# A change to a kernel

A Trainium2 kernel in raw Bass. Each change is traced through the code before it is run; then its result is given, and at the end why.

## The inputs

The reference program's inputs, by name, type and shape:

~~~text
L0_attn_x: float32 [4, 2048, 512]
L0_attn_W_kv_down: float32 [512, 128]
L0_attn_W_k_up: float32 [128, 512]
L0_attn_W_v_up: float32 [128, 512]
L0_attn_W_q: float32 [512, 512]
L0_attn_W_q_rope: float32 [512, 32]
L0_attn_W_k_rope: float32 [128, 32]
L0_attn_W_o: float32 [512, 512]
L0_ffn_W_r: float32 [512, 512]
L0_ffn_W_k: float32 [512, 512]
L0_ffn_W_v: float32 [512, 512]
L0_ffn_mu_r: float32 [512]
L0_ffn_mu_k: float32 [512]
L0_c: float32 [4, 512]
L0_wmod: float32 [512, 3072]
~~~

## The kernel

This version passes the check below. Parts that the changes do not touch are left out, as marked.

~~~python
from contextlib import ExitStack
import concourse.bass as bass
from concourse import mybir
F32 = mybir.dt.float32
F32R = mybir.dt.float32r
ALU = mybir.AluOpType
ACT = mybir.ActivationFunctionType
AX_X = mybir.AxisListType.X
P = 128
NB, T, D = 4, 2048, 512
NH, HD, DR = 16, 32, 32
DC = 128
CH = 512
NCH = NB * T // CH
TCH = T // CH
NC = D // P
TB = CH // P
GH = P // HD
# ... lines 19 to 22 left out
MASKED = -1e30
def as_f32(ap):
    return ap.bitcast(F32)
def waits(eng, *pairs):
    pairs = [(sem, v if isinstance(v, int) else eng.snap(v)) for sem, v in pairs]
    for sem, v in pairs:
        eng.wait_ge(sem, v)
def wait_alone(eng, sem, value, mark):
    eng.wait_ge(sem, value)
    eng.sem_inc(mark, 1)
def three_pass(mm, out, stat, mov, first=True, last=True):
    mm(out, stat[0], mov[0], start=first, stop=False)
    mm(out, stat[1], mov[0], start=False, stop=False)
    return mm(out, stat[0], mov[1], start=False, stop=last)
def setup(nc, keep, dram, scratch, prj):
    with ExitStack() as ctx:
        sb = lambda n, s, d: ctx.enter_context(nc.sbuf_tensor("mod_" + n, s, d))
        sem = lambda n: ctx.enter_context(nc.semaphore("mod_" + n))
# ... lines 41 to 46 left out
        ps_col = ctx.enter_context(nc.psum_tensor("mod_ps_col", [P, 4, NC, NB], F32))
        ps_row = ctx.enter_context(nc.psum_tensor("mod_ps_row", [NB, 6, D], F32))
        c_in, w_in = sem("c_in"), [sem(f"w_in{part}") for part in range(6)]
# ... lines 50 to 55 left out
        def _(sp):
            for c in range(NC):
                sp.dma_start(c_t[:, c, :], dram["c"][:, c * P:(c + 1) * P].rearrange("b p -> p b"), allow_slow_non_contiguous=True).then_inc(c_in, 16)
            for part in COLUMN_PARTS + GATE_PARTS:
                cols = slice(part * D, (part + 1) * D)
                sp.dma_start(wmod[:, :, cols], dram["wmod"].rearrange("(c p) n -> p c n", p=P)[:, :, cols]).then_inc(w_in[part], 16)
# ... lines 62 to 66 left out
        def _(act):
            act.wait_ge(c_in, 16 * NC)
            nc.scalar.activation(e_t[:], c_t[:], ACT.Exp, scale=-1.0).then_inc(e_done, 1)
            act.wait_ge(prj["w_in"], 16 * WEIGHT_LOADS)
# ... lines 71 to 73 left out
        def _(pool):
            pool.memset(keep["ident_f"][:], 0.0).then_inc(fill, 1)
            pool.memset(keep["mask_qk"][:], 0.0).then_inc(fill, 1)
# ... lines 77 to 82 left out
        def _(dve):
# ... lines 84 to 96 left out
            dve.tensor_tensor(s_t[:], c_t[:], e_t[:], ALU.mult).then_inc(s_ready, 1)
            for i, part in enumerate(COLUMN_PARTS):
                dve.wait_ge(row_ready, i + 1)
                dve.tensor_copy(rows[:, i, :], ps_row[:, part, :]).then_inc(rows_ready, 1)
# ... lines 101 to 111 left out
            dve.scalar_tensor_tensor(out=gate[:], in0=gabs[:], scalar=0.25, in1=graw[:],
                                     op0=ALU.max, op1=ALU.mult).then_inc(gate_ready, 1)
            for i, (raw, (hi, lo)) in enumerate(prj["weights"]):
                dve.wait_ge(w_hi, i + 1)
                dve.tensor_tensor(lo[:], raw[:], as_f32(hi[:]), ALU.subtract).then_inc(w_lo, 1)
        @block.tensor
        def _(pe):
            pe.wait_ge(s_ready, 1)
            for part in COLUMN_PARTS + GATE_PARTS:
                pe.wait_ge(w_in[part], 16)
                for c in range(NC):
                    mm = pe.matmul(ps_row[:, part, :], s_t[:, c, :], wmod[:, c, part * D:(part + 1) * D],
                                   start=(c == 0), stop=(c == NC - 1))
                mm.then_inc(row_ready, 1)
            pe.wait_ge(filled, 2)
            for i in range(4):
                pe.wait_ge(rows_ready, i + 1)
                for c in range(NC):
                    mm = pe.transpose(ps_col[:, i, c, :], rows[:, i, c * P:(c + 1) * P], keep["ident_f"][0:NB, 0:NB])
                mm.then_inc(col_ready, 1)
# ... lines 132 to 135 left out
def load_projection(sp, dram, prj):
    w_in, x_v = prj["w_in"], dram["x"].rearrange("b (t m p) d -> (b t) p m d", m=TB, p=P)
    sp.dma_start(prj["x_sb"][:], x_v[0]).then_inc(prj["x_in"], 16)
# ... lines 139 to 141 left out
    sp.dma_start(qrraw[:, :, 0:DR], qr).then_inc(w_in, 16)
    sp.dma_start(qrraw[:, :, DR:DR + DR // 2], qr[:, :, DR // 2:]).then_inc(w_in, 16)
    sp.dma_start(qrraw[:, :, DR + DR // 2:], qr[:, :, 0:DR // 2]).then_inc(w_in, 16)
    sp.dma_start(wraw[:], dram["w_q"].rearrange("(c p) n -> p c n", p=P)).then_inc(w_in, 16)
    sp.dma_start(krraw[:, 0:DR], dram["w_kr"]).then_inc(w_in, 16)
    sp.dma_start(krraw[:, DR:DR + DR // 2], dram["w_kr"][:, DR // 2:]).then_inc(w_in, 16)
    sp.dma_start(krraw[:, DR + DR // 2:], dram["w_kr"][:, 0:DR // 2]).then_inc(w_in, 16)
    sp.dma_start(upraw[:, 0, :], dram["w_kup"]).then_inc(w_in, 16)
    sp.dma_start(upraw[:, 1, :], dram["w_vup"]).then_inc(w_in, 16)
    sp.dma_start(prj["rot_tab"][:], dram["rope"][0]).then_inc(prj["tab_in"], 16)
def projection_buffers(nc, ctx):
    sb = lambda n, s, d: ctx.enter_context(nc.sbuf_tensor("prj_" + n, s, d))
    pair = lambda n, s: (sb(n + "_hi", s, F32R), sb(n + "_lo", s, F32R))
    weights = [(sb(n + "_raw", s, F32), pair(n, s)) for n, s in (
        ("w_down", [P, NC, DC]), ("w_qr", [P, NC, 2 * DR]), ("w_q", [P, NC, D]), ("w_kr", [P, 2 * DR]), ("w_up", [P, 2, D]))]
    prj = {"weights": weights, "x_sb": sb("x_sb", [P, TB, D], F32),
           "rot_tab": sb("rot_tab", [2 * DR, CH], F32)}
    for n in ("w_in", "x_in", "tab_in"):
        prj[n] = ctx.enter_context(nc.semaphore("prj_" + n))
    return prj
def projection(nc, keep, dram, scratch, prj, ops):
    with ExitStack() as ctx:
        sb = lambda n, s, d: ctx.enter_context(nc.sbuf_tensor("prj_" + n, s, d))
        sem = lambda n: ctx.enter_context(nc.semaphore("prj_" + n))
        pair = lambda n, s: (sb(n + "_hi", s, F32R), sb(n + "_lo", s, F32R))
        w_down, w_qr, w_q, w_kr, w_up = (w for raw, w in prj["weights"])
        x_sb, rot_tab, x_in, tab_in = (prj[n] for n in ("x_sb", "rot_tab", "x_in", "tab_in"))
# ... lines 169 to 171 left out
        rstd = sb("rstd", [P, TB], F32)
        xn, up_raw = prj["weights"][2][0], prj["weights"][4][0]
        h_f = sb("h_f", [P, NC, CH], F32)
        h = pair("h", [P, NC, CH])
# ... lines 176 to 182 stand in the diff
        ps = ctx.enter_context(nc.psum_tensor("prj_ps_proj", [P, 4, CH], F32))
        bn_done, mv_done, veps_done, rstd_done = sem("bn_done"), sem("mv_done"), sem("veps_done"), sem("rstd_done")
        xn_ready, t_ready, hf_ready = sem("xn_ready"), sem("t_ready"), sem("hf_ready")
        hhi_ready, hlo_ready = sem("hhi_ready"), sem("hlo_ready")
# ... lines 187 to 193 stand in the diff
        USES = [len(range(s, NGRP, 4)) for s in range(4)]
        HI = {g: i + 1 for i, g in enumerate(g for g in GRP if g not in ("qr", "kr") and g[0] != "v")}
        def was_taken(g, n):
            i = IDX[g]
            return taken[i % 4], USES[i % 4] * n + i // 4 + 2
        def bank_free(g, n):
            i = IDX[g]
            return taken[i % 4], USES[i % 4] * n + i // 4 + 1
        def ready(g, n):
            return grp_ready, NGRP * n + IDX[g] + 1
        sp_mark, dve_mark = sem("sp_mark"), sem("dve_mark")
        block = ctx.enter_context(nc.Block())
        @block.sync
        def _(sp):
# ... lines 208 to 213 left out
            def body(n, load_x, load_tab):
                if load_x:
                    wait_alone(sp, xn_ready, TB * (n + 1) + TB, sp_mark)
                    sp.dma_start(x_sb[:], x_v[n + 2]).then_inc(x_in, 16)
                wait_alone(sp, hi_ready, len(HI) * n + HI["q3"], sp_mark)
                sp.dma_start(to["q_hi"][n], as_f32(q[0][:])).then_inc(st_q, 16)
                wait_alone(sp, *was_taken("q3", n), sp_mark)
                wait_alone(sp, *was_taken("q2", n), sp_mark)
                wait_alone(sp, *was_taken("q1", n), sp_mark)
                wait_alone(sp, *was_taken("q0", n), sp_mark)
                sp.dma_start(to["q_lo"][n], as_f32(q[1][:])).then_inc(st_q, 16)
                wait_alone(sp, rot_hi, 2 * n + 2, sp_mark)
                if load_tab:
                    sp.dma_start(rot_tab[:], dram["rope"][n + 1]).then_inc(tab_in, 16)
                for j in range(2):
                    sp.dma_start(to_r[0][j][n], as_f32(rot[0][:, j, :])).then_inc(st_r, 16)
                wait_alone(sp, rot_lo, 2 * n + 2, sp_mark)
                for j in range(2):
                    sp.dma_start(to_r[1][j][n], as_f32(rot[1][:, j, :])).then_inc(st_r, 16)
                wait_alone(sp, hi_ready, len(HI) * n + HI["k3"], sp_mark)
                sp.dma_start(to["k_hi"][n], as_f32(k[0][:])).then_inc(st_k, 16)
                for g in ("k3", "k2", "k1", "k0"):
                    wait_alone(sp, *was_taken(g, n), sp_mark)
                sp.dma_start(to["k_lo"][n], as_f32(k[1][:])).then_inc(st_k, 16)
                for g in ("v0", "v1", "v2", "v3"):
                    wait_alone(sp, *was_taken(g, n), sp_mark)
                sp.dma_start(to_v[n], v_sb[:]).then_inc(st_v, 16)
            load_q_a, load_q_b, load_k_a, _, load_v, _ = operand_loads(sp, scratch, ops)
            early = [lambda: load_k_a(0, 0), lambda: load_q_a(0, 0), lambda: load_k_a(0, 1), lambda: load_q_a(0, 1),
                     lambda: load_k_a(0, 2), lambda: load_k_a(0, 3), lambda: [load_v(0, j) for j in range(TCH)],
                     lambda: load_q_b(0, 0)]
            for n in range(NCH):
# ... lines 246 to 253 stand in the diff
                dve.sem_inc(t, 1)
            def layernorm(n):
                dve.wait_ge(x_in, 16 * n + 16)
# ... lines 257 to 262 left out
                dve.tensor_scalar(veps[:], mv[:, :, 1], EPS, None, ALU.add).then_inc(veps_done, 1)
            def normalise(n, reuse):
# ... lines 265 to 267 left out
                for m in range(TB):
                    dve.tensor_scalar(xn[:, m, :], x_sb[:, m, :], mv[:, m, 0:1], rstd[:, m:m + 1],
                                      ALU.subtract, ALU.mult).then_inc(xn_ready, 1)
            def modulate(n, reuse):
                for c in range(NC):
                    dve.wait_ge(t_ready, NC * n + c + 1)
                    if reuse:
                        dve.wait_ge(hlo_ready, NC * n - NC + c + 1)
                    dve.tensor_scalar(h_f[:, c, :], ps_t[:, c, :], keep["mod"][:, 1, c, bass.ds(n, 1)],
                                      keep["mod"][:, 0, c, bass.ds(n, 1)], ALU.mult, ALU.add).then_inc(hf_ready, 1)
            def rotate(g, j, n, reuse):
                if j == 0:
# ... lines 280 to 302 stand in the diff
                low_q(0)
                rotate("kr", 1, n, reuse)
# ... lines 305 to 318 stand in the diff
            body(0, True, False)
            for n in range(1, NCH - 1):
                body(n, True, True)
            body(NCH - 1, False, True)
        @block.scalar
        def _(act):
            for s in (st_q, st_k, st_v, st_r):
                act.sem_inc(s, 1)
            def split_h(n, c, reuse):
                if reuse and c == 0:
                    act.wait_ge(*ready("q3", n - 1))
                act.wait_ge(hf_ready, NC * n + c + 1)
                act.copy(h[0][:, c, :], h_f[:, c, :]).then_inc(hhi_ready, 1)
            def high_part(g, dst, n, store, per):
                act.wait_ge(*ready(g, n))
                if store is not None:
                    act.wait_ge(store, per * n + 1)
                act.copy(dst, ps[:, IDX[g] % 4, :]).then_inc(hi_ready, 1)
            def take_v(m, n):
                act.wait_ge(*ready(f"v{m}", n))
                act.wait_ge(st_v, 16 * n + 1)
                b = IDX[f"v{m}"] % 4
                act.copy(v_sb[:, :, m, :], ps[:, b, :].rearrange("p (g c) -> p g c", g=NG)).then_inc(taken[b], 1)
            def rotary_high(j, n):
                act.wait_ge(rot_sum, 2 * n + j + 1)
                act.wait_ge(st_r, 64 * n + 1)
                act.copy(rot[0][:, j, :], rot_f[:, j, :]).then_inc(rot_hi, 1)
            def body(n, nxt):
# ... lines 347 to 358 left out
                for c in range(NC):
                    if nxt:
# ... lines 361 to 363 left out
                    action()
            for c in range(NC):
                split_h(0, c, False)
# ... lines 367 to 372 stand in the diff
                pool.wait_ge(veps_done, n + 1)
                pool.tensor_tensor(rstd[:], veps[:], keep["minus_half"][:], ALU.pow).then_inc(rstd_done, 1)
            def low_h(n):
                for c in range(NC):
                    pool.wait_ge(hhi_ready, NC * n + c + 1)
                    pool.tensor_tensor(h[1][:, c, :], h_f[:, c, :], as_f32(h[0][:, c, :]), ALU.subtract).then_inc(hlo_ready, 1)
            def low_rotary(j, n):
                pool.wait_ge(rot_hi, 2 * n + j + 1)
                pool.tensor_tensor(rot[1][:, j, :], rot_f[:, j, :], as_f32(rot[0][:, j, :]), ALU.subtract).then_inc(rot_lo, 1)
            def body(n, nxt):
                if nxt:
# ... lines 384 to 394 left out
        def _(pe):
            mm = pe.matmul
            def transposes(n, reuse):
                pe.wait_ge(xn_ready, TB * n + TB)
                if reuse:
                    pe.wait_ge(hf_ready, NC * n)
                for c in range(NC):
                    for m in range(TB):
                        last = pe.transpose(ps_t[:, c, m * P:(m + 1) * P], xn[:, m, c * P:(c + 1) * P], keep["ident_f"][:])
                    last.then_inc(t_ready, 1)
            def over_channels(g, w, lo_col, width, n):
                pe.wait_ge(*bank_free(g, n))
                for c in range(NC):
                    if IDX[g] == 0:
                        pe.wait_ge(hlo_ready, NC * n + c + 1)
                    last = three_pass(mm, ps[0:width, IDX[g] % 4, :],
                                      [a[:, c, lo_col:lo_col + width] for a in w], [a[:, c, :] for a in h],
                                      first=(c == 0), last=(c == NC - 1))
                last.then_inc(grp_ready, 1)
# ... lines 414 to 419 stand in the diff
                over_channels("c", w_down, 0, DC, n)
                over_channels("qr", w_qr, 0, 2 * DR, n)
# ... lines 422 to 438 stand in the diff
            body(NCH - 1, False)
STEPS = [TB * (j + 1) for j in range(TCH)]
FIRST = [sum(STEPS[:j]) for j in range(TCH)]
# ... lines 442 to 444 left out
MBANKS = 3
# ... lines 446 to 450 left out
def sums_made():
    made, read_by = [], {}
    for j, owners in enumerate(SHARE_OF):
        mine = [i for i, o in enumerate(owners) if o == "G"]
        if j == 0:
            made.append((j, "head"))
        for n, i in enumerate(mine):
            if n:
                made.append((j, i))
            read_by[j, i] = len(made) + (n == 0)
# ... lines 461 to 466 stand in the diff
    for s in due:
        j = max(j for j in range(TCH) if FIRST[j] <= s)
        own += GH * step_width(s) * (2 if SHARE_OF[j][s - FIRST[j]] == "T" else 1)
    return own / CH + GH * any(FIRST[j] == (2 * m) % NSTEP for j in range(TCH))
PIECE, CLOSING = 2.8, 19
def deal(items, pairs):
# ... lines 473 to 484 left out
    assert sum(map(len, out.values())) == len(items)
    return out
def maximum_plan():
    plan = {t: [] for t in range(NU * NSTEP + 1)}
    half = NSTEP // 2
# ... lines 490 to 496 stand in the diff
            spans = [(sum((part[p] for p in order), []), range(half * u - half + 12, half * u + 11))]
        for items, pairs in spans:
            for t, some in deal(items, pairs).items():
                plan[t] += some
    for t in range(NU * NSTEP - 1, -1, -1):
        for it in plan[t]:
            if it[2] != "turn" and it[1:] == max_pieces(it[1])[-1]:
                plan[t + 1].append((*it[:2], "turn"))
    return plan
def operands(nc, ctx):
    sb = lambda n, s, d: ctx.enter_context(nc.sbuf_tensor("att_" + n, s, d))
    sems = lambda n: [ctx.enter_context(nc.semaphore(f"att_{n}{j}")) for j in range(TCH)]
# ... lines 509 to 515 stand in the diff
        names = ("w_o", "w_r", "w_v", "w_k", "att")
        return {n: ctx.enter_context(nc.sbuf_tensor("raw_" + n, [P, NC, D], F32)) for n in names}
def late_operands(nc, ctx, ops):
    sb = lambda n: ctx.enter_context(nc.sbuf_tensor("att_" + n, [P, GH, CH], F32R))
    ops["q_a"].append(sb("q_a2"))
    ops["k_next"] = sb("k_next")
    ops["w_in"] = [ctx.enter_context(nc.semaphore(f"ffn_w_in_{a}")) for a in "orkv"]
    ops["att_in"] = ctx.enter_context(nc.semaphore("ffn_att_in"))
def operand_loads(sp, scratch, ops, k_b=None, kb_in=None):
    heads = {a: scratch[a].rearrange("n (h r) t -> n r h t", h=GH) for a in ("q_hi", "q_lo", "k_hi", "k_lo")}
    def rotary(a, i):
        return scratch[a][i % NCH][:, None, :].broadcast_to([DR, GH, CH])
    def load_q_a(u, j):
        i = TCH * u + j
        for row, src in ((0, heads["q_hi"][i]), (HD, rotary("qr_hi", i)),
                         (2 * HD, heads["q_hi"][i]), (3 * HD, rotary("qr_hi", i))):
            sp.dma_start(as_f32(ops["q_a"][j][row:row + HD, :, :]), src).then_inc(ops["q_in"][j], 16)
    def load_q_b(u, j):
        i = TCH * u + j
        for row, src in ((0, heads["q_lo"][i]), (HD, rotary("qr_lo", i))):
            sp.dma_start(as_f32(ops["q_b"][j][row:row + HD, :, :]), src).then_inc(ops["qb_in"][j], 16)
    def load_k_a(u, j):
        i = TCH * u + j
        for row, src in ((0, heads["k_hi"][i]), (HD, rotary("kr_hi", i)),
                         (2 * HD, heads["k_lo"][i]), (3 * HD, rotary("kr_lo", i))):
            sp.dma_start(as_f32(ops["k_a"][row:row + HD, :, j * CH:(j + 1) * CH]), src).then_inc(ops["k_in"][j], 16)
    def load_k_b(u, j):
        i = TCH * u + j
        for row, src in ((0, heads["k_hi"][i]), (HD, rotary("kr_hi", i))):
            sp.dma_start(as_f32(k_b[row:row + HD, :, j * CH:(j + 1) * CH]), src).then_inc(kb_in[j], 16)
    def load_v(u, j):
        sp.dma_start(ops["v"][:, j, :, :], scratch["v"][TCH * u + j]).then_inc(ops["v_in"][j], 16)
    return load_q_a, load_q_b, load_k_a, load_k_b, load_v, (heads, rotary)
def attention(nc, keep, scratch, ops, dram):
    with ExitStack() as ctx:
        sb = lambda n, s, d: ctx.enter_context(nc.sbuf_tensor("att_" + n, s, d))
        sem = lambda n: ctx.enter_context(nc.semaphore("att_" + n))
        k_a, v = ops["k_a"], ops["v"]
        k_b = sb("k_b", [2 * HD + 1, GH, T], F32R)
        ops["q_a"].append(sb("q_a3", [P, GH, CH], F32R))
        ops["q_b"] += [sb(f"q_b{j}", [2 * HD + 1, GH, CH], F32R) for j in range(1, TCH)]
        q_a, q_b = ops["q_a"], ops["q_b"]
# ... lines 558 to 566 stand in the diff
        ps_d = ctx.enter_context(nc.psum_tensor("att_ps_d", [P, CH], F32))
# ... lines 568 to 574 stand in the diff
        sum_added = sem("sum_added")
        o_copied = sem("o_copied")
        closed = sem("closed")
        rden_ready = sem("rden_ready")
# ... lines 579 to 589 stand in the diff
        LAST = [it for it in ORDER if it[1:] == max_pieces(it[1])[-1]]
        def from_next(item):
            u, j, *_, kc = item
            return u > 0 and j < TCH - 1 and kc == 0
        assert NSTEP % RING == 0
        MADE, READ_BY = sums_made()
        def heads_ready(u, s, hh):
            return GH * (NSTEP * u + s) + hh + 1 + SBANKS
# ... lines 598 to 612 left out
        sp_mark, pool_mark = sem("sp_mark"), sem("pool_mark")
        block = ctx.enter_context(nc.Block())
        @block.sync
        def _(sp):
# ... lines 617 to 620 left out
            def load_k_next(u):
                i = TCH * u
                for row, src in ((0, heads["k_hi"][i]), (HD, rotary("kr_hi", i)),
                                 (2 * HD, heads["k_lo"][i]), (3 * HD, rotary("kr_lo", i))):
                    sp.dma_start(as_f32(k_next[row:row + HD, :, :]), src).then_inc(kn_in, 16)
            def place_max(u, j):
                wait_alone(sp, piece_taken, turned(u, j), sp_mark)
                sp.dma_start(as_f32(q_b[j][2 * HD:2 * HD + 1, :, :]).rearrange("o h (r t) -> o (h r) t", t=P),
                             as_f32(neg_max[:, j, :])).then_inc(m_in[j], 16)
            def store_o(u, j):
                wait_alone(sp, o_ready, TCH * u + j + 2, sp_mark)
                sp.dma_start(scratch["o"][TCH * u + j], o_sb[j % 2][:]).then_inc(o_stored, 16)
            def load_weight(i):
                name = ("w_o", "w_r", "w_k", "w_v")[i]
                sp.dma_start(ops["raw"][name][:], dram[name].rearrange("(c p) n -> p c n", p=P)).then_inc(ops["w_in"][i], 16)
            def load_for_last_stage(j):
                wait_alone(sp, scores_ready, GH * (NSTEP * (NU - 1) + FIRST[j] + STEPS[j]), sp_mark)
                if j == 0:
                    wait_alone(sp, o_stored, 16 * (TCH * (NU - 2)), sp_mark)
                    sp.dma_start(ops["raw"]["att"][:], scratch["o"].rearrange("(g n) p t -> n p g t", g=NG)[0]).then_inc(ops["att_in"], 16)
# ... lines 641 to 644 left out
            def body(u, nxt):
                if u:
                    store_o(u - 1, TCH - 1)
                if nxt:
                    load_k_next(u + 1)
                    wait_alone(sp, scores_ready, GH * (NSTEP * u + STEPS[0]), sp_mark)
# ... lines 651 to 655 left out
                if nxt:
                    wait_alone(sp, scores_ready, GH * (NSTEP * u + FIRST[1] + STEPS[1]), sp_mark)
# ... lines 658 to 662 left out
                if nxt:
                    wait_alone(sp, scores_ready, GH * (NSTEP * u + FIRST[2] + STEPS[2]), sp_mark)
# ... lines 665 to 668 left out
                if nxt:
                    for c in range(TCH - 1):
                        wait_alone(sp, scores_ready, GH * (NSTEP * u + FIRST[TCH - 1] + TB * (c + 1)), sp_mark)
                        load_k_a(u + 1, c)
                        load_k_b(u + 1, c)
                        wait_alone(sp, pv_done, NSTEP * u + FIRST[TCH - 1] + TB * (c + 1) + RING, sp_mark)
# ... lines 675 to 677 left out
                    wait_alone(sp, scores_ready, GH * (NSTEP * u + NSTEP), sp_mark)
                    place_max(u + 1, 1)
                    load_k_a(u + 1, TCH - 1)
                    load_q(u + 1, TCH - 1)
                    load_k_b(u + 1, TCH - 1)
                    wait_alone(sp, pv_done, NSTEP * (u + 1) + RING, sp_mark)
                    load_v(u + 1, TCH - 1)
# ... lines 685 to 691 stand in the diff
            for u in range(NU):
                body(u, u + 1 < NU)
            store_o(NU - 1, TCH - 1)
            sp.wait_ge(o_stored, 16 * NU * TCH)
        @block.scalar
        def _(act):
            act.sem_inc(probs_ready, SBANKS)
            def place_first_max(j):
                act.wait_ge(piece_taken, turned(0, j))
                act.dma_start(as_f32(q_b[j][2 * HD:2 * HD + 1, :, :]).rearrange("o h (r t) -> o (h r) t", t=P),
                              as_f32(neg_max[:, j, :])).then_inc(m_in[j], 16)
            act.sem_inc(o_copied, 1)
# ... lines 704 to 709 stand in the diff
                        act.wait_ge(pv_done, t + 1)
                        if owner(t - RING) != "T":
                            act.wait_ge(sum_added, summed(*STEP_OF[t - RING]))
                    act.activation(probs[t % RING][:, hh, c0:CH], ps_s[(GH * t + hh) % SBANKS][:, c0:CH], ACT.Exp,
# ... lines 714 to 723 stand in the diff
                if t == STEPS[0] - 1:
                    place_first_max(1)
                if t in CLOSE_AT:
                    take_output(*CLOSE_AT[t])
        @block.vector
        def _(dve):
            dve.sem_inc(o_ready, 1)
            dve.sem_inc(rden_ready, TB)
            def maxima(items):
                for item in items:
                    j, seq, bank = item[1], PLACE[item], PLACE[item] % MBANKS
                    dve.wait_ge(piece_ready, seq + 1)
                    if item[2] == "turn":
                        dve.tensor_scalar(neg_max[:, j, :], ps_m[0:GH * TB, bank, 0:P], -1.0, None,
                                          ALU.mult).then_inc(piece_taken, 1)
                        continue
                    _, _, hh, r, kc = item
                    top = piece_max[:, j, hh * TB + r, kc:kc + 1]
                    if kc < j:
                        dve.tensor_reduce(top, ps_m[:, bank, :], AX_X, ALU.max).then_inc(piece_taken, 1)
                    else:
                        width = (r + 1) * P
                        dve.tensor_tensor_reduce(ps_m[:, bank, 0:width], ps_m[:, bank, 0:width], keep["mask_qk"][:, CH - width:CH],
                                                 1.0, MASKED, ALU.add, ALU.max, top).then_inc(piece_taken, 1)
                    if item in LAST:
                        dve.wait_ge(piece_taken, seq + 1)
                        dve.tensor_reduce(row_max[:, j, :], piece_max[:, j, :, 0:j + 1], AX_X, ALU.max).then_inc(max_ready, 1)
# ... lines 751 to 755 left out
            def normalise(u, j):
                waits(dve, (rden_ready, TB * (TCH * u + j + 2)), (o_copied, TCH * u + j + 2))
                dve.tensor_tensor(o_sb[j % 2][:], o_sb[j % 2][:], ps_d[:], ALU.mult).then_inc(o_ready, 1)
            extras = {t: [] for t in range(NU * NSTEP + LAG + 2)}
            for t, (u, j) in CLOSE_AT.items():
# ... lines 761 to 767 stand in the diff
                    maxima(items[len(items) * n // (len(extra) + 1):len(items) * (n + 1) // (len(extra) + 1)])
                    if n < len(extra):
                        extra[n]()
        @block.gpsimd
# ... lines 772 to 778 stand in the diff
                                   channel_multiplier=-1).then_inc(cleared, 1)
            def add(u, j, i, mine):
                s = FIRST[j] + i
# ... lines 782 to 785 left out
                else:
                    pool.wait_ge(probs_ready, heads_ready(u, s, GH - 1))
                if i == mine[1]:
# ... lines 789 to 792 left out
                    pool.tensor_tensor(sum_g[:, :, c0:CH], first[:, :, c0:CH], new, ALU.add).then_inc(sum_added, 1)
                else:
                    pool.wait_ge(sum_added, summed(u, j, i) - 1)
                    pool.tensor_tensor(sum_g[:, :, c0:CH], sum_g[:, :, c0:CH], new, ALU.add).then_inc(sum_added, 1)
            def body(u):
                for j in range(TCH):
# ... lines 799 to 803 left out
                    for what, i in order:
                        if what == "clear" and i >= TB * j:
                            wait_alone(pool, probs_ready, heads_ready(u, FIRST[j] + i, GH - 1), pool_mark)
# ... lines 807 to 812 left out
        def _(pe):
            mm = pe.matmul
# ... lines 815 to 817 left out
            def maximum(item):
                place = PLACE[item]
                bank = place % MBANKS
                u, j = item[:2]
                if place >= MBANKS:
                    pe.wait_ge(piece_taken, place - MBANKS + 1)
                if item[2] == "turn":
                    pe.wait_ge(max_ready, LAST.index((u, *max_pieces(j)[-1])) + 1)
                    pe.transpose(ps_m[0:GH * TB, bank, 0:P], row_max[:, j, :], keep["ident_f"][:]).then_inc(piece_ready, 1)
                    return
                _, _, hh, r, kc = item
                if hh == 0 and r == 0:
                    if kc == 0:
                        pe.wait_ge(q_in[j], loads(u))
                    if from_next(item):
                        pe.wait_ge(kn_in, 4 * 16 * u)
                    else:
                        pe.wait_ge(k_in[kc], loads(u))
                width = CH if kc < j else (r + 1) * P
                keys = k_next[:, hh, 0:width] if from_next(item) else k_a[:, hh, kc * CH:kc * CH + width]
                mm(ps_m[:, bank, 0:width], q_a[j][:, hh, r * P:(r + 1) * P], keys, start=True, stop=True).then_inc(piece_ready, 1)
            def scores(u, j, i, hh):
                s = FIRST[j] + i
                at = GH * (NSTEP * u + s) + hh
                bank = at % SBANKS
                c0 = max(0, i - TB * j) * P
# ... lines 844 to 849 stand in the diff
                out = ps_s[bank]
                mm(out[:, c0:CH], k_a[:, hh, i * P:(i + 1) * P], q_a[j][:, hh, c0:CH], start=True, stop=False)
                last = mm(out[:, c0:CH], k_b[:, hh, i * P:(i + 1) * P], q_b[j][0:2 * HD + 1, hh, c0:CH], start=False, stop=True)
                last.then_inc(scores_ready, 1)
            def over_keys(out, stat, mov, start, stop, c0=0):
                for hh in range(GH):
                    last = mm(out[hh * HD:(hh + 1) * HD, c0:CH], stat(hh), mov[:, hh, c0:CH],
                              start=start, stop=stop, skip_group_check=True)
                return last
            ones = lambda hh: keep["ones32"][:]
            def weighted_values(u, j, i):
# ... lines 861 to 864 left out
                else:
                    pe.wait_ge(probs_ready, heads_ready(u, s, GH - 1))
                if i == 0:
                    pe.wait_ge(o_copied, TCH * u + j + 1)
                if i == TB * j:
                    pe.wait_ge(v_in[j], 16 * u + 16)
                last = over_keys(ps_o, lambda hh: v[:, i // TB, i % TB, hh * HD:(hh + 1) * HD], probs[s % RING],
                                 start=(i == 0), stop=(i == STEPS[j] - 1), c0=c0)
                if SHARE_OF[j][i] == "T":
                    first = j > 0 and i == SHARE_OF[j].index("T")
# ... lines 875 to 878 left out
            def close_denominators(u, j):
                opens = j == 0 or "T" not in SHARE_OF[j]
                if opens:
                    pe.wait_ge(o_ready, TCH * u + j + 1)
# ... lines 883 to 890 stand in the diff
                closing = CLOSE_AT.get(t)
                if closing and closing[1] == 0:
                    parts.append(lambda: close_denominators(*closing))
# ... lines 894 to 896 left out
                for n, part in enumerate(parts):
                    part()
                    for it in items[len(items) * n // len(parts):len(items) * (n + 1) // len(parts)]:
                        maximum(it)
                if closing and closing[1] > 0:
                    close_denominators(*closing)
def feedforward(nc, keep, dram, scratch, out, ops):
    with ExitStack() as ctx:
        sb = lambda n, s, d: ctx.enter_context(nc.sbuf_tensor("ffn_" + n, s, d))
        sem = lambda n: ctx.enter_context(nc.semaphore("ffn_" + n))
# ... lines 907 to 927 left out
        ps_t = ctx.enter_context(nc.psum_tensor("ffn_ps_t2", [P, NC, CH], F32))
        ps = ctx.enter_context(nc.psum_tensor("ffn_ps_ffn", [P, 4, CH], F32))
# ... lines 930 to 940 left out
        taken = [sem(f"taken{s}") for s in range(4)]
# ... lines 942 to 962 left out
        dve_mark, pool_mark, sp_mark = sem("dve_mark"), sem("pool_mark"), sem("sp_mark")
        block = ctx.enter_context(nc.Block())
        @block.sync
        def _(sp):
# ... lines 967 to 980 left out
            def body(n, ahead):
                if ahead:
                    wait_alone(sp, att_lo, NG * (n + 2), sp_mark)
                    sp.dma_start(att_f[:], att_v[n + 2]).then_inc(att_in, 16)
                    wait_alone(sp, x1_ready, TB * (n + 2), sp_mark)
                    sp.dma_start(x_sb[:], x_v[n + 2]).then_inc(x_in, 16)
                wait_alone(sp, y_ready, TB * n + TB + 1, sp_mark)
# ... lines 988 to 992 left out
            sp.wait_ge(y_stored, 16 * NCH + 1)
        @block.vector
        def _(dve):
# ... lines 996 to 998 left out
            def output_weight_low(c):
                dve.wait_ge(wo_hi, c + 1)
                dve.tensor_tensor(w_o[1][:, c, :], w_raw[0][:, c, :], as_f32(w_o[0][:, c, :]), ALU.subtract).then_inc(wo_lo, 1)
            def weight_low(i):
                w = (w_o, w_r, w_k, w_v)[i]
                dve.wait_ge(w_hi, i)
                dve.tensor_tensor(w[1][:], ps_t[:], as_f32(w[0][:]), ALU.subtract).then_inc(w_lo, 1)
            def attention_out(n, part=range(TB)):
                b = n // TCH
                dve.wait_ge(x1_copied, TB * n + 1)
                for m in part:
                    dve.wait_ge(*o_ready(m, n))
                    dve.tensor_tensor(x1[:, m, :], ps[:, m, :], gate[:, bass.ds(b, 1), 0, :].rearrange("p o d -> p (o d)"),
                                      ALU.mult).then_inc(taken[m], 1)
            def layernorm(n):
# ... lines 1014 to 1020 left out
                dve.tensor_scalar(veps[:], mv[:, :, 1], EPS, None, ALU.add).then_inc(veps_done, 1)
            def normalise(n):
                dve.wait_ge(rstd_done, n + 1)
                for m in range(TB):
                    dve.tensor_scalar(xn[:, m, :], x1[:, m, :], mv[:, m, 0:1], rstd[:, m:m + 1],
                                      ALU.subtract, ALU.mult).then_inc(xn_ready, 1)
# ... lines 1027 to 1217 left out
        def _(pe):
            mm = pe.matmul
# ... lines 1220 to 1292 left out
def adaln_block(nc, dram, out):
# ... lines 1294 to 1301 left out
    with ExitStack() as ctx:
        sb = lambda n, s, d: ctx.enter_context(nc.sbuf_tensor(n, s, d))
        keep = {
            "ident_f": sb("ident_f", [P, P], F32),
            "mask_qk": sb("mask_qk", [P, CH], F32),
# ... lines 1307 to 1311 left out
        with ExitStack() as held:
            ops = operands(nc, held)
            with ExitStack() as first:
                prj = projection_buffers(nc, first)
# ... lines 1316 to 1345 left out
~~~

## The check

Each version is built for the chip and then run in the instruction-level simulator with its race detector on. The run must end, and the outputs must be finite and agree with the reference within bounds. A version can fail by a data race, a semaphore race, a deadlock, NaN or inf, wrong values, a read of memory that it has not written, or a refusal by the build. The simulator fills memory that was never written with NaN and refuses most reads of bytes that still belong to an earlier tile.

## Change 1, to the kernel above

~~~diff
--- before.py
+++ after.py
@@ -176,7 +176,7 @@
         ckv = pair("ckv", [P, CH])
         q, k = pair("q", [P, NG, CH]), pair("k", [P, NG, CH])
         v_sb = sb("v_sb", [P, NG, TB, P], F32)
-        rot_a, rot_b = up_raw[0:DR, :, :], sb("rot_b", [DR, 2, CH], F32)
+        rot_a, rot_b = up_raw[0:DR, :, :], prj["weights"][0][0][0:DR, :, :].rearrange("p c n -> p (c n)")
         rot_f = sb("rot_f", [DR, 2, CH], F32)
         rot = pair("rot", [DR, 2, CH])
         ps_t = ctx.enter_context(nc.psum_tensor("prj_ps_t", [P, NC, CH], F32))
@@ -187,7 +187,16 @@
         grp_ready, hi_ready = sem("grp_ready"), sem("hi_ready")
         rot_mul, rot_sum, rot_hi, rot_lo = sem("rot_mul"), sem("rot_sum"), sem("rot_hi"), sem("rot_lo")
         taken = [sem(f"taken{s}") for s in range(4)]
-        st_q, st_k, st_v, st_r = sem("st_q"), sem("st_k"), sem("st_v"), sem("st_r")
+        st_q, st_k, st_v, st_r = (ops[n] for n in ("st_q", "st_k", "st_v", "st_r"))
+        k_a, q_a, piece_max, row_max, neg_max = (ops[n] for n in ("k_a", "q_a", "piece_max", "row_max", "neg_max"))
+        piece_ready, piece_taken, max_ready = (ops[n] for n in ("piece_ready", "piece_taken", "max_ready"))
+        q_in, k_in = ops["q_in"], ops["k_in"]
+        DIAGONAL = max_pieces(0)
+        AHEAD = pieces_ahead()
+        UPTO = {g: 2 * i + 2 for i, g in enumerate(("q1", "k0", "q2", "k1", "q3", "k2"))}
+        UPTO["k3"] = len(DIAGONAL)
+        UPTO.update({f"v{m}": len(DIAGONAL) + 1 + 4 * (m + 1) for m in range(TB)})
+        FROM = dict(zip(UPTO, [0, *UPTO.values()]))
         GRP = ["c", "qr", "q0", "kr", "q1", "k0", "q2", "k1", "q3", "k2", "k3", "v0", "v1", "v2", "v3"]
         NGRP = len(GRP)
         IDX = {g: i for i, g in enumerate(GRP)}
@@ -246,8 +255,6 @@
                 body(n, n < NCH - 2, n < NCH - 1)
                 if FIRST_EARLY <= n < FIRST_EARLY + len(early):
                     early[n - FIRST_EARLY]()
-            for s, per in ((st_q, 32), (st_k, 32), (st_v, 16), (st_r, 64)):
-                sp.wait_ge(s, per * NCH + 1)
         @block.vector
         def _(dve):
             for t in taken:
@@ -280,23 +287,44 @@
                     dve.wait_ge(tab_in, 16 * n + 16)
                 dve.wait_ge(*ready(g, n))
                 b = IDX[g] % 4
+                if reuse or j:
+                    dve.wait_ge(rot_sum, 2 * n + j)
                 dve.tensor_tensor(rot_a[:, j, :], ps[0:DR, b, :], rot_tab[0:DR, :], ALU.mult).then_inc(rot_mul, 1)
-                dve.tensor_tensor(rot_b[:, j, :], ps[DR:2 * DR, b, :], rot_tab[DR:2 * DR, :], ALU.mult).then_inc(taken[b], 1)
+                dve.tensor_tensor(rot_b, ps[DR:2 * DR, b, :], rot_tab[DR:2 * DR, :], ALU.mult).then_inc(taken[b], 1)
                 dve.wait_ge(rot_mul, 2 * n + j + 1)
                 dve.wait_ge(*was_taken(g, n))
                 if reuse:
                     dve.wait_ge(rot_lo, 2 * n + j - 1)
-                dve.tensor_tensor(rot_f[:, j, :], rot_a[:, j, :], rot_b[:, j, :], ALU.add).then_inc(rot_sum, 1)
+                dve.tensor_tensor(rot_f[:, j, :], rot_a[:, j, :], rot_b, ALU.add).then_inc(rot_sum, 1)
             def low_part(g, dst, hi, n, store, per):
                 dve.wait_ge(hi_ready, len(HI) * n + HI[g])
                 if store is not None:
                     dve.wait_ge(store, per * n + 1)
                 b = IDX[g] % 4
                 dve.tensor_tensor(dst, ps[:, b, :], as_f32(hi), ALU.subtract).then_inc(taken[b], 1)
+            def maxima_ahead(g):
+                for seq in range(FROM[g], UPTO[g]):
+                    j, *piece = AHEAD[seq]
+                    dve.wait_ge(piece_ready, seq + 1)
+                    if piece == ["turn"]:
+                        dve.tensor_scalar(neg_max[:, j, :], ps_t[0:GH * TB, seq % TB, 0:P], -1.0, None, ALU.mult).then_inc(piece_taken, 1)
+                        continue
+                    hh, r, kc = piece
+                    top = piece_max[:, j, hh * TB + r, kc:kc + 1]
+                    if kc < j:
+                        dve.tensor_reduce(top, ps_t[:, seq % TB, :], AX_X, ALU.max).then_inc(piece_taken, 1)
+                        continue
+                    width = (r + 1) * P
+                    dve.tensor_tensor_reduce(ps_t[:, seq % TB, 0:width], ps_t[:, seq % TB, 0:width], keep["mask_qk"][:, CH - width:CH],
+                                             1.0, MASKED, ALU.add, ALU.max, top).then_inc(piece_taken, 1)
+                    if seq + 1 == len(DIAGONAL):
+                        dve.wait_ge(piece_taken, seq + 1)
+                        dve.tensor_reduce(row_max[:, j, :], piece_max[:, j, :, 0:j + 1], AX_X, ALU.max).then_inc(max_ready, 1)
             def body(n, nxt, reuse):
                 low_q = lambda g: low_part(f"q{g}", q[1][:, g, :], q[0][:, g, :], n, st_q, 32)
                 low_k = lambda g: low_part(f"k{g}", k[1][:, g, :], k[0][:, g, :], n, st_k, 32)
                 low_part("c", ckv[1][:], ckv[0][:], n, None, 0)
+                ahead = (lambda g: None) if nxt else maxima_ahead
                 if nxt:
                     layernorm(n + 1)
                 rotate("qr", 0, n, reuse)
@@ -305,14 +333,22 @@
                 if nxt:
                     normalise(n + 1, True)
                 low_q(1)
+                ahead("q1")
                 low_k(0)
+                ahead("k0")
                 low_q(2)
+                ahead("q2")
                 low_k(1)
+                ahead("k1")
                 if nxt:
                     modulate(n + 1, True)
                 low_q(3)
+                ahead("q3")
                 low_k(2)
+                ahead("k2")
                 low_k(3)
+                for g in ("k3", "v0", "v1", "v2", "v3"):
+                    ahead(g)
             layernorm(0)
             normalise(0, False)
             modulate(0, False)
@@ -367,6 +403,9 @@
             for n in range(0, NCH - 1):
                 body(n, True)
             body(NCH - 1, False)
+            act.wait_ge(piece_taken, len(DIAGONAL) + 1)
+            act.dma_start(as_f32(ops["q_b"][0][2 * HD:2 * HD + 1, :, :]).rearrange("o h (r t) -> o (h r) t", t=P),
+                          as_f32(neg_max[:, 0, :])).then_inc(ops["m_in"][0], 16)
         @block.gpsimd
         def _(pool):
             def inv_std(n):
@@ -414,6 +453,24 @@
             def from_latent(g, stat, mov, width, n):
                 pe.wait_ge(*bank_free(g, n))
                 three_pass(mm, ps[0:width, IDX[g] % 4, :], stat, mov).then_inc(grp_ready, 1)
+            def maxima_ahead(g):
+                for seq in range(FROM[g], UPTO[g]):
+                    j, *piece = AHEAD[seq]
+                    if seq == 0:
+                        pe.wait_ge(hf_ready, NC * NCH)
+                        pe.wait_ge(k_in[0], 4 * 16)
+                        pe.wait_ge(q_in[0], 4 * 16)
+                    if seq >= TB:
+                        pe.wait_ge(piece_taken, seq - TB + 1)
+                    if piece == ["turn"]:
+                        pe.wait_ge(max_ready, 1)
+                        pe.wait_ge(q_in[1], 4 * 16)
+                        pe.transpose(ps_t[0:GH * TB, seq % TB, 0:P], row_max[:, j, :], keep["ident_f"][:]).then_inc(piece_ready, 1)
+                        continue
+                    hh, r, kc = piece
+                    width = CH if kc < j else (r + 1) * P
+                    mm(ps_t[:, seq % TB, 0:width], q_a[j][:, hh, r * P:(r + 1) * P], k_a[:, hh, kc * CH:kc * CH + width],
+                       start=True, stop=True).then_inc(piece_ready, 1)
             def body(n, nxt):
                 product_q = lambda g: over_channels(f"q{g}", w_q, g * P, P, n)
                 product_k = lambda g: from_latent(f"k{g}", [a[:, 0, g * P:(g + 1) * P] for a in w_up], [a[:] for a in ckv], P, n)
@@ -422,17 +479,26 @@
                 product_q(0)
                 pe.wait_ge(*was_taken("c", n))
                 from_latent("kr", [a[:] for a in w_kr], [a[:] for a in ckv], 2 * DR, n)
+                ahead = (lambda g: None) if nxt else maxima_ahead
                 product_q(1)
+                ahead("q1")
                 product_k(0)
+                ahead("k0")
                 product_q(2)
+                ahead("q2")
                 product_k(1)
+                ahead("k1")
                 if nxt:
                     transposes(n + 1, True)
                 product_q(3)
+                ahead("q3")
                 product_k(2)
+                ahead("k2")
                 product_k(3)
+                ahead("k3")
                 for m in range(TB):
                     from_latent(f"v{m}", [a[:, m * P:(m + 1) * P] for a in ckv], [a[:, 1, :] for a in w_up], P, n)
+                    ahead(f"v{m}")
             transposes(0, False)
             for n in range(0, NCH - 1):
                 body(n, True)
@@ -461,6 +527,8 @@
     return made, read_by
 def max_pieces(j):
     return [(j, hh, r, kc) for kc in range(j + 1) for hh in range(GH) for r in range(TB)]
+def pieces_ahead():
+    return max_pieces(0) + [(0, "turn")] + [it for it in max_pieces(1) if it[-1] == 0]
 def streams(m):
     own = sum(2 * GH * step_width(s) for s in (2 * m, 2 * m + 1))
     due = [(2 * m - 2) % NSTEP, (2 * m - 1) % NSTEP]
@@ -490,7 +558,7 @@
     for u in range(NU):
         part = {(j, kc): [(u, *it) for it in max_pieces(j) if it[-1] == kc] for j in range(TCH) for kc in range(j + 1)}
         if u == 0:
-            spans = [(part[1, 0] + part[1, 1], range(0, 1)), (part[2, 0] + part[2, 1] + part[2, 2], range(2, 5)),
+            spans = [(part[1, 1], range(0, 1)), (part[2, 0] + part[2, 1] + part[2, 2], range(2, 5)),
                      (sum((part[3, kc] for kc in range(TCH)), []), range(5, 11))]
         else:
             order = ((0, 0), (1, 0), (2, 0), (1, 1), (2, 1), (2, 2), (3, 0), (3, 1), (3, 2), (3, 3))
@@ -509,7 +577,11 @@
     return {"k_a": sb("k_a", [P, GH, T], F32R), "v": sb("v", [P, TCH, TB, P], F32),
             "q_a": [sb(f"q_a{j}", [P, GH, CH], F32R) for j in range(2)],
             "q_b": [sb("q_b0", [P, GH, CH], F32R)],
-            "q_in": sems("q_in"), "k_in": sems("k_in"), "qb_in": sems("qb_in"), "v_in": sems("v_in")}
+            "q_in": sems("q_in"), "k_in": sems("k_in"), "qb_in": sems("qb_in"), "v_in": sems("v_in"), "m_in": sems("m_in"),
+            "piece_max": sb("piece_max", [P, TCH, GH * TB, TCH], F32), "row_max": sb("row_max", [P, TCH, GH * TB], F32),
+            "neg_max": sb("neg_max", [GH * TB, TCH, P], F32R),
+            **{n: ctx.enter_context(nc.semaphore("att_" + n)) for n in ("piece_ready", "piece_taken", "max_ready")},
+            **{n: ctx.enter_context(nc.semaphore("prj_" + n)) for n in ("st_q", "st_k", "st_v", "st_r")}}
 def raw_views(nc):
     with ExitStack() as ctx:
         ctx.enter_context(nc.sbuf_tensor("under_raw", [P, GH * T + TCH * TB * P], F32))
@@ -558,9 +630,7 @@
         probs = [sb(f"probs{i}", [P, GH, CH], F32) for i in range(RING)]
         k_next = ops["k_next"]
         sum_g = sb("sum_g", [P, GH, CH], F32)
-        piece_max = sb("piece_max", [P, TCH, GH * TB, TCH], F32)
-        row_max = sb("row_max", [P, TCH, GH * TB], F32)
-        neg_max = sb("neg_max", [GH * TB, TCH, P], F32R)
+        piece_max, row_max, neg_max = (ops[n] for n in ("piece_max", "row_max", "neg_max"))
         o_sb = [sb(n, [P, CH], F32) for n in ("o_sb0", "o_sb1")]
         ps_s = [ctx.enter_context(nc.psum_tensor(f"att_ps_s{i}", [P, CH], F32)) for i in range(SBANKS)]
         ps_o = ctx.enter_context(nc.psum_tensor("att_ps_o", [P, CH], F32))
@@ -568,7 +638,8 @@
         ps_m = ctx.enter_context(nc.psum_tensor("att_ps_m", [P, MBANKS, CH], F32))
         q_in, k_in, qb_in, v_in = (ops[n] for n in ("q_in", "k_in", "qb_in", "v_in"))
         kb_in = [sem(f"kb_in{j}") for j in range(TCH)]
-        m_in = [sem(f"m_in{j}") for j in range(TCH)]
+        m_in = ops["m_in"]
+        st_q, st_k, st_v, st_r = (ops[n] for n in ("st_q", "st_k", "st_v", "st_r"))
         scores_ready = sem("scores_ready")
         probs_ready = sem("probs_ready")
         pv_done = sem("pv_done")
@@ -579,11 +650,10 @@
         kn_in = sem("kn_in")
         o_ready = sem("o_ready")
         o_stored = sem("o_stored")
-        piece_ready, piece_taken = sem("piece_ready"), sem("piece_taken")
-        max_ready = sem("max_ready")
+        piece_ready, piece_taken, max_ready = (ops[n] for n in ("piece_ready", "piece_taken", "max_ready"))
         ones_ready = sem("ones_ready")
         cleared = sem("cleared")
-        AHEAD = [(0, *it) for it in max_pieces(0)] + [(0, 0, "turn")]
+        AHEAD = [(0, *it) for it in pieces_ahead()]
         PLAN = maximum_plan()
         ORDER = AHEAD + [it for t in sorted(PLAN) for it in PLAN[t]]
         PLACE = {it: n for n, it in enumerate(ORDER)}
@@ -685,7 +755,8 @@
             load_k_b(0, 0)
             load_k_b(0, 1)
             load_q_b(0, 1)
-            wait_alone(sp, m_in[0], 16, sp_mark)
+            for s, per in ((st_q, 32), (st_k, 32), (st_v, 16), (st_r, 64)):
+                wait_alone(sp, s, per * NCH + 1, sp_mark)
             for j in range(2, TCH):
                 load_q(0, j)
                 load_k_b(0, j)
@@ -704,6 +775,8 @@
             def exponentials(t):
                 u, j, i = STEP_OF[t]
                 c0 = max(0, i - TB * j) * P
+                if t in (0, 2, 4):
+                    act.wait_ge(*((st_q, 32 * NCH + 1), (st_k, 32 * NCH + 1), (st_v, 16 * NCH + 1))[t // 2])
                 for hh in range(GH):
                     act.wait_ge(scores_ready, GH * t + hh + 1)
                     if hh == 0 and t >= RING:
@@ -714,10 +787,11 @@
                                    scale=SCALE).then_inc(probs_ready, 1)
             def take_output(u, j):
                 act.wait_ge(pv_done, NSTEP * u + FIRST[j] + STEPS[j] + RING)
+                if u == 0 and j == 0:
+                    act.wait_ge(st_r, 64 * NCH + 1)
                 if TCH * u + j >= 2:
                     act.wait_ge(o_stored, 16 * (TCH * u + j - 1))
                 act.copy(o_sb[j % 2][:], ps_o[:]).then_inc(o_copied, 1)
-            place_first_max(0)
             for t in range(NU * NSTEP + LAG):
                 if t < NU * NSTEP:
                     exponentials(t)
@@ -761,7 +835,6 @@
                 for r in range(TB):
                     extras[t + 1 + r // 2].append(lambda u=u, j=j, r=r: invert(u, j, r))
                 extras[t + 2].append(lambda u=u, j=j: normalise(u, j))
-            maxima(AHEAD)
             for t, extra in extras.items():
                 items = PLAN.get(t, [])
                 for n in range(len(extra) + 1):
@@ -772,7 +845,11 @@
         def _(pool):
             pool.sem_inc(sum_added, len(MADE))
             pool.sem_inc(closed, 1)
-            pool.memset(as_f32(k_b[2 * HD:2 * HD + 1, :, :]), 1.0).then_inc(ones_ready, 1)
+            pool.memset(as_f32(k_b[2 * HD:2 * HD + 1, :, 0:CH]), 1.0).then_inc(ones_ready, 1)
+            pool.memset(as_f32(k_b[2 * HD:2 * HD + 1, :, CH:T]), 1.0).then_inc(ones_ready, 1)
+            pool.wait_ge(ones_ready, 2)
+            pool.wait_ge(st_v, 16 * NCH + 1)
+            pool.wait_ge(st_r, 64 * NCH + 1)
             def clear_future(u, j, i):
                 at = probs[(FIRST[j] + i) % RING][:, :, (i - TB * j) * P:(i - TB * j + 1) * P]
                 pool.affine_select(out=at, in_=at, compare_op=ALU.is_ge, fill=0.0, base=0, pattern=[[0, GH], [1, P]],
@@ -844,6 +921,8 @@
                 need = [(probs_ready, at + 1)]
                 if i == 0 and hh == 0:
                     need += [(qb_in[j], 2 * 16 * (u + 1)), (m_in[j], 16 * u + 16)]
+                if u == 0 and j == 1 and i == 0 and hh == 0:
+                    need += [(ones_ready, 2)]
                 if i == TB * j and hh == 0:
                     need += [(k_in[j], loads(u)), (kb_in[j], 2 * 16 * (u + 1))]
                 waits(pe, *need)
@@ -883,8 +962,6 @@
                 pe.wait_ge(sum_added, summed(u, j, SHARE_OF[j].rindex("G")))
                 last = over_keys(ps_d, ones, sum_g, start=opens, stop=(j > 0))
                 last.then_inc(closed, 1)
-            for item in AHEAD:
-                maximum(item)
             pe.wait_ge(ones_ready, 1)
             for t in range(NU * NSTEP + LAG):
                 parts = [lambda hh=hh: scores(*STEP_OF[t], hh) for hh in range(GH) if t < NU * NSTEP]
~~~

### Trace

1. Hunks in order.
 - `rot_b` becomes a single [32, 512] view of the raw w_down tensor.
 - The `st_*` semaphores and maxima buffers come from `ops`. `UPTO`, `FROM` and `AHEAD` are added.
 - Sync drops its closing `st_*` waits.
 - `rotate` waits on `rot_sum`.
 - Vector and tensor gain `maxima_ahead` over `ps_t`.
 - Scalar issues the `neg_max[:, 0, :]` DMA at the end of the projection.
 - `pieces_ahead` is added, and the u=0 plan loses part (1,0).
 - `operands` grows.
 - Attention loses its own maxima prologue. It gains `st_*` waits on sync, scalar and gpsimd, splits the `k_b` memset, and PE waits for `ones_ready` 2.

2. `rot_b`. Raw w_down is [P, 4, 128], so rows 0:32 rearranged give [32, 512], matching `rot_f[:, j, :]`. Its printed reader is the `lo` subtraction in setup's block, before projection. Can the one buffer be overwritten early? Before each write the vector queue waits `rot_sum >= 2n+j`. At n=0, j=0 there is no earlier sum. At n=0, j=1 it waits for 1; at n=15, j=1 for 31. Each value counts every earlier add. The add itself waits `was_taken(g, n)`, which the `rot_b` write increments. Closed.

3. Piece tables. `max_pieces(0)` is 4·4 = 16 items. `pieces_ahead()` is 16 + 1 + 16 = 33. `UPTO`: q1 2, k0 4, q2 6, k1 8, q3 10, k2 12, k3 16, v0 21, v1 25, v2 29, v3 33. `FROM` is the same list shifted by one, so 0..32 are covered once on both engines.

4. `ps_t` reuse. Does piece 0 land on transposes still being read? PE waits `hf_ready >= NC * NCH` = 64, the last read by `modulate(15)`, made in vector body 14. Piece seq uses bank seq % 4 and from seq 4 waits `piece_taken >= seq-3`: seq 4 waits for 1, seq 16 for 13, seq 32 for 29. Each is the release of that same bank, and vector waits `piece_ready >= seq+1`. PE never writes a bank that vector is reading, so the collision the Trainium skill's PSUM page describes is not met.

5. Deadlock across PE, vector and scalar in body 15. PE's q2 pieces (4, 5) need vector's q1 pieces, which follow `low_q(1)`, fed by PE's earlier q1 product. PE's k3 pieces 12..15 need takes 9..12, made at vector's q3 and k2 stages; those need products already issued. v0's turn needs `max_ready` 1, raised after seq 15 at vector's k3 stage, following `low_k(3)`; that needs scalar's copy of k3, whose product precedes. Product v0 needs bank 3 released by k1, earlier still. No cycle.

6. Operands of the early pieces. `k_in[0]` and `q_in[0]` get four DMAs of 16, hence 64, as waited; `q_in[1]` is waited at the turn, before seq 17 reads `q_a[1]`. These loads are among the first four of `early`. `FIRST_EARLY` is left out; it governs when they issue, but they wait on nothing from body 15's maxima. `row_max` is reduced after `piece_taken >= 16`, so a same-engine stale read is avoided.

7. Scalar's DMA of `neg_max` waits `piece_taken >= 17`, which is the turn's write. It targets row 64 of `q_b[0]`, disjoint from the rows 0..63 of `load_q_b(0, 0)`. PE waits `m_in[0] >= 16` at its first score. The dropped sync wait on `m_in[0]` also ordered later increments: u=1's turn comes after PE passed that score, so the order still holds.

8. Attention bookkeeping. `ORDER` starts with the 33 items, so the next item has PLACE 33, bank 0, waiting `piece_taken >= 31`, and the counters continue since they live in `ops`. `LAST` holds (0,0,3,3,0) at index 0, so `max_ready` 1 matches. Part (1,1) has kc = 1, so it skips the `q_in[1]` wait, but PE made that wait in step 6. Its turn falls by t=2; `place_first_max(1)` is issued after t=3. Consistent.

9. The sharp question: sync no longer drains the stores, so do attention's buffers overwrite q, k, v_sb or rot while DMAs read them? Bytes per partition are counted from the end of `ops`, assuming late operands reuse the projection's start (those lines are left out), NG = 4 (implied by q0..q3) and about 160 bytes for lines 169-171.
 - Projection weights with x_sb and rot_tab: 57088. Then h_f and h to about 81824, ckv to 85920, q to 102304, k to 118688, v_sb to 126880, rot_f to 130976, rot to 139168.
 - Attention: q_a2 and k_next 16384, k_b to 49152, q_a3 to 57344, q_b1..3 to 81920. All lie below q, so the early `load_k_b`, `load_q_b` and both memsets touch no store source.
 - RING must divide 40; 8 would not fit, and 5 fits. probs0 and 1 cover ckv and q: t=0 waits `st_q` 513. probs2 and 3 reach k: t=2 waits `st_k`. probs4 reaches v_sb: t=4 waits `st_v`. sum_g (122880..131072) covers v_sb, rot_f and the edge of rot: gpsimd waits `st_v` and `st_r`. o_sb (131072..135168) covers rot: `take_output(0, 0)` waits `st_r` 1025.
 
 Every overlap has its wait, and the waits stand in the order the buffers are first written.

10. DRAM order. `load_k_b(0, 0)` and `(0, 1)` read chunks 0 and 1, stored long before and ordered by scalar's `store` waits. Loads for j=2, 3 and later u follow sync's four drains. Closed.

11. Ones row. PE waits 1 for keys 0..511, all that j=0 reads (i = 0..3). At j=1, i=0 it waits 2, before i=4 reads past 512. Both memsets are on gpsimd, whose cores pass through the queue in the same order.

12. Space. `ops` gains 1024 + 256 + 2048 = 3328 bytes and projection loses the 4096-byte `rot_b`, so it shrinks by 768. Attention only moves the bytes. Setup grows by 3328; its total cannot be formed. `k_a` and `v` remain first in `operands`, as `under_raw` expects. Semaphore names are moved, not duplicated.

13. No fault was found. The riskiest new access is attention overwriting v_sb and rot while undrained stores read them, through probs4, sum_g and o_sb. It is closed by scalar's waits at t in (0, 2, 4), `act.wait_ge(st_r, 64 * NCH + 1)` and gpsimd's two waits. Remaining doubt is the exact layout in the left-out lines and setup's space. The forecast is a pass.

Verdict before the run: it passes the check (chance of passing: 85 in 100).

### Result

The version failed with a data race.

~~~text
RaceCondition: Single-core race (core 0)
READ(att_q_a2) without proper synchronization with prior op WRITE(raw_att) that updates ffn_att_in to 16, but this READ only waited on ffn_att_in >= 0. The prior op is SDMA packets on HWDGE queue of SP (qSPDynamicHW) engines 0,1,2,3,4,5,6,7,8,9,10,11,12,13,14,15 (#1209 on engine 0).
Prior Instruction I-7153 :  SP DMACopy out=[dt.float32@raw_att_set:[[2048, 128], [512, 4], [1, 512]]] in=[dt.float32@s_o_set:[[512, 128], [1048576, 4], [1, 512]]] queue=qSPDynamicHW mode=Copy oob_is_err=True cce_op=AluOpType.bypass single_packet=False ant_dge_precooked=True  update:S[ffn_att_in]+=16
Current Instruction I-38410 :  PE Matmult wait:S[att_piece_taken]>=2549 out=[dt.float32@att_ps_m_set+512:[[1536, 128], [1, 256]]] in=[dt.float32r@att_k_a_set+5120:[[8192, 128], [1, 256]], dt.float32r@att_q_a2_set+1152:[[2048, 128], [1, 128]]] start_tensor_calc=True stop_tensor_calc=True tile_size=(128, 128) tile_position=(0, 0)  update:S[att_piece_ready]++1
~~~

## Trying a fix

The DMA of `raw_att` raises `ffn_att_in` to 16; the PE read of `att_q_a2` waits only for `att_piece_taken` 2549. `raw_views` starts 40960 bytes above its base, so `raw_w_k` covers 65536..73728 and `raw_att` 73728..81920. Those were exactly `q_a2` and `k_next`. The change put `piece_max`, `row_max` and `neg_max`, 3328 bytes, before them, so `q_a2` now spans 68864..77056. `raw_att` covers its elements from 1216; the read takes 1152..1279, piece (2, 2, 1, 2) of u=15, not ordered against that load. `raw_w_k` now covers the maxima buffers too. `q_a2` and `k_next` must return to their slots with the maxima above them. Moving the raw views instead could break feedforward's left-out layout. Reserving both slots early costs projection 16384 bytes, so `w_q_raw` and `x_sb`, of equal size, go there through released handles, as `raw_views` does.

~~~diff
--- before.py
+++ after.py
@@ -150,10 +150,10 @@
     sp.dma_start(upraw[:, 1, :], dram["w_vup"]).then_inc(w_in, 16)
     sp.dma_start(prj["rot_tab"][:], dram["rope"][0]).then_inc(prj["tab_in"], 16)
-def projection_buffers(nc, ctx):
+def projection_buffers(nc, ctx, ops):
     sb = lambda n, s, d: ctx.enter_context(nc.sbuf_tensor("prj_" + n, s, d))
     pair = lambda n, s: (sb(n + "_hi", s, F32R), sb(n + "_lo", s, F32R))
-    weights = [(sb(n + "_raw", s, F32), pair(n, s)) for n, s in (
+    weights = [(ops["under"]["w_q_raw"] if n == "w_q" else sb(n + "_raw", s, F32), pair(n, s)) for n, s in (
         ("w_down", [P, NC, DC]), ("w_qr", [P, NC, 2 * DR]), ("w_q", [P, NC, D]), ("w_kr", [P, 2 * DR]), ("w_up", [P, 2, D]))]
-    prj = {"weights": weights, "x_sb": sb("x_sb", [P, TB, D], F32),
+    prj = {"weights": weights, "x_sb": ops["under"]["x_sb"],
            "rot_tab": sb("rot_tab", [2 * DR, CH], F32)}
     for n in ("w_in", "x_in", "tab_in"):
@@ -578,4 +578,6 @@
             "q_a": [sb(f"q_a{j}", [P, GH, CH], F32R) for j in range(2)],
             "q_b": [sb("q_b0", [P, GH, CH], F32R)],
+            "under": projection_views(nc),
+            "q_a2": sb("q_a2", [P, GH, CH], F32R), "k_next": sb("k_next", [P, GH, CH], F32R),
             "q_in": sems("q_in"), "k_in": sems("k_in"), "qb_in": sems("qb_in"), "v_in": sems("v_in"), "m_in": sems("m_in"),
             "piece_max": sb("piece_max", [P, TCH, GH * TB, TCH], F32), "row_max": sb("row_max", [P, TCH, GH * TB], F32),
@@ -583,4 +585,7 @@
             **{n: ctx.enter_context(nc.semaphore("att_" + n)) for n in ("piece_ready", "piece_taken", "max_ready")},
             **{n: ctx.enter_context(nc.semaphore("prj_" + n)) for n in ("st_q", "st_k", "st_v", "st_r")}}
+def projection_views(nc):
+    with ExitStack() as ctx:
+        return {n: ctx.enter_context(nc.sbuf_tensor("prj_" + n, [P, NC, D], F32)) for n in ("w_q_raw", "x_sb")}
 def raw_views(nc):
     with ExitStack() as ctx:
@@ -589,7 +594,5 @@
         return {n: ctx.enter_context(nc.sbuf_tensor("raw_" + n, [P, NC, D], F32)) for n in names}
 def late_operands(nc, ctx, ops):
-    sb = lambda n: ctx.enter_context(nc.sbuf_tensor("att_" + n, [P, GH, CH], F32R))
-    ops["q_a"].append(sb("q_a2"))
-    ops["k_next"] = sb("k_next")
+    ops["q_a"].append(ops["q_a2"])
     ops["w_in"] = [ctx.enter_context(nc.semaphore(f"ffn_w_in_{a}")) for a in "orkv"]
     ops["att_in"] = ctx.enter_context(nc.semaphore("ffn_att_in"))
@@ -1390,5 +1393,5 @@
             ops = operands(nc, held)
             with ExitStack() as first:
-                prj = projection_buffers(nc, first)
+                prj = projection_buffers(nc, first, ops)
                 setup(nc, keep, dram, scratch, prj)
                 projection(nc, keep, dram, scratch, prj, ops)
~~~

`raw_w_k` again matches `q_a2`, `raw_att` matches `k_next`, and the maxima buffers lie just above the raw views. Projection gives up 16384 bytes and gets them back in the two views, so setup, `ckv`, `q`, `k`, `v_sb` and attention's later buffers keep their addresses and the store waits stay valid. Remaining risks are left-out uses of these buffers, the allocator's treatment of the early handles, and a fault later in the last stage. None is visible, so a pass is likely. Chance of passing: 87 in 100.

The patched version passed the check.

The calls of `raw_views` and `late_operands` stand in left-out lines, so the byte positions given above assume where each begins. The race message and the pass agree with them: the raw views again lie on `q_a2` and `k_next`, so the patch cures the fault without a new wait and gives up no part of the change. `raw_w_k` no longer covers the maxima buffers; no run showed that overlap racing. That moving the raw views could break feedforward rests on left-out lines, and u=15 takes `NU` as 16. The patched version was not run on a chip.

## Why change 1 failed

The rule that decides it comes from the code: `raw_views` places its tensors by address, over buffers that the attention still uses, and is safe only while the waits before each raw load cover the last uses of what lies beneath.

`load_for_last_stage(0)` waits for the last unit's j=0 scores and for older output stores. That suited `k_next`, the buffer beneath `raw_att` before the change. Neither wait orders the j=2 readers of `q_a2`, so the exact overlay was what protected it.

A chip could be harmed. Unless it lands late, the load replaces the last 3328 bytes of `q_a2`, which the last unit's j=2 maxima and scores still read.

The trace in hindsight. Step 12 went wrong: "`k_a` and `v` remain first in `operands`, as `under_raw` expects." It assumed that the pad fixes only the start of the raw tensors, and did not lay out what lies under them. The printed `names = ("w_o", "w_r", "w_v", "w_k", "att")`, 8192 bytes each, would have shown it. Those five must fall on `q_a0`, `q_a1`, `q_b0`, `q_a2` and `k_next`, and bytes inserted after `q_b0` break the last two. The waits and target in `load_for_last_stage` are printed as well.

Step 9 made a byte map from the end of `ops`, but used it only for projection stores, so this alias never entered it. Step 13 therefore named the wrong riskiest access.

To carry over. When a change adds tensors to a set that another allocation overlays by address through a padding tensor, recompute in bytes where each overlay tensor falls, and check that the waits before its load cover every earlier use, read or write, of what now lies beneath.
